# A change to a kernel

A Trainium2 kernel in Tile. Each change is traced through the code before it is run; then its result is given, and at the end why.

## The inputs

The reference program's inputs, by name, type and shape:

~~~text
L0_attn_x: float32 [8, 512, 256]
L0_attn_norm1_w: float32 [256]
L0_attn_norm2_w: float32 [256]
L0_attn_in_proj_w: float32 [1280, 256]
L0_attn_out_proj_w: float32 [256, 256]
L0_attn_fc_w: float32 [1024, 256]
L0_attn_proj_w: float32 [256, 1024]
L0_ffn_gate_w: float32 [8, 256]
L0_ffn_gate_b: float32 [8]
L0_ffn_w1: float32 [8, 256, 1024]
L0_ffn_b1: float32 [8, 1024]
L0_ffn_w3: float32 [8, 256, 1024]
L0_ffn_b3: float32 [8, 1024]
L0_ffn_w2: float32 [8, 512, 256]
L0_ffn_b2: float32 [8, 256]
L0_ffn_sw1: float32 [256, 1024]
L0_ffn_sb1: float32 [1024]
L0_ffn_sw3: float32 [256, 1024]
L0_ffn_sb3: float32 [1024]
L0_ffn_sw2: float32 [512, 256]
L0_ffn_sb2: float32 [256]
L1_attn_Wq: float32 [256, 1024]
L1_attn_Wk: float32 [256, 1024]
L1_attn_Wv: float32 [256, 512]
L1_attn_Wa: float32 [256, 8]
L1_attn_Wb: float32 [256, 8]
L1_attn_Wg: float32 [256, 512]
L1_attn_Wo: float32 [512, 256]
L1_attn_A_log: float32 [8]
L1_attn_dt_bias: float32 [8]
L1_attn_conv_q: float32 [1024, 4]
L1_attn_conv_k: float32 [1024, 4]
L1_attn_conv_v: float32 [512, 4]
L1_attn_o_norm_w: float32 [64]
L1_ffn_Wg: float32 [256, 1]
L1_ffn_Wq: float32 [256, 256]
L1_ffn_Wk: float32 [256, 256]
L1_ffn_Wv: float32 [256, 256]
L1_ffn_Wo: float32 [256, 256]
~~~

## The kernel

This version passes the check below. Parts that the changes do not touch are left out, as marked.

~~~python
import math
from contextlib import ExitStack
import numpy as np
import concourse.bacc as bacc
import concourse.bass as bass
import concourse.tile as tile
from concourse import mybir
from concourse.bass_utils import run_bass_kernel_spmd
from concourse._compat import with_exitstack
from concourse.masks import make_identity
F32 = mybir.dt.float32
R32 = mybir.dt.float32r
U32 = mybir.dt.uint32
# ... lines 14 to 17 left out
PSUM = bass.MemoryType.PSUM
DRAM = bass.MemoryType.DRAM
P = 128
B, T, D = 8, 512, 256
NT = T // P
DK = D // P
RES = 1.0 / math.sqrt(2.0)
E, I2 = 8, 1024
ALPHA, LIMIT = 1.702, 7.0
SLOTS = 256
# ... lines 28 to 31 left out
TILES = (2 * B * T - E) // SLOTS + E
# ... lines 33 to 38 left out
class Pair:
    def __init__(self, pool, shape, name, **kw):
        tag = kw.pop("tag", name)
        self.hi = pool.tile(shape, R32, name=f"{name}_hi", tag=f"{tag}_hi", **kw)
        self.lo = pool.tile(shape, R32, name=f"{name}_lo", tag=f"{tag}_lo", **kw)
    def __getitem__(self, key):
        p = object.__new__(Pair)
        p.hi, p.lo = self.hi[key], self.lo[key]
        return p
@with_exitstack
def block(ctx: ExitStack, tc: tile.TileContext, a: dict, out: bass.AP, parts="ABCD"):
    nc = tc.nc
    V, S, G, TE = nc.vector, nc.scalar, nc.gpsimd, nc.tensor
    const = ctx.enter_context(tc.tile_pool(name="const", bufs=1))
    def cst(shape, name):
        return const.tile(shape, F32, name=name, tag=name)
    ident = cst([P, P], "ident")
    make_identity(nc, ident)
    eps5 = cst([P, 1], "eps5")
    G.memset(eps5, 1e-5)
    eps6 = cst([P, 1], "eps6")
    G.memset(eps6, 1e-6)
    epsf = cst([P, 1], "epsf")
    G.memset(epsf, float(np.finfo(np.float32).eps))
    one = cst([P, 1], "one")
    G.memset(one, 1.0)
    def affine(ap, pattern, base, cm, op=ALU.is_ge, fill=0.0):
        G.affine_select(out=ap, in_=ap, pattern=pattern, compare_op=op, fill=fill, base=base, channel_multiplier=cm)
    def f32(ap):
        return ap.bitcast(F32)
    def products(ps, terms):
        n = 3 * len(terms)
        i = 0
        for l, r in terms:
            for x, y in ((l.hi, r.hi), (l.hi, r.lo), (l.lo, r.hi)):
                TE.matmul(ps, x, y, start=i == 0, stop=i == n - 1)
                i += 1
    def moments(pool, x, n):
        st = pool.tile([P, NT, 6], F32, name=f"st{n}", tag="st")
        mv = pool.tile([P, NT, 2], F32, name=f"mv{n}", tag="mv")
        for t in range(NT):
            V.bn_stats(st[:, t, :], x[:, t, :])
            V.bn_aggr(mv[:, t, :], st[:, t, :])
        return mv
    def seq(ap):
        return ap.rearrange("(t p) d -> p t d", p=P)
    def rows(ap):
        return ap.rearrange("(c p) f -> p c f", p=P)
    dram = ctx.enter_context(tc.tile_pool(name="dram", bufs=1, space=DRAM))
    x1 = [dram.tile([T, D], F32, name=f"x1_{b}") for b in range(B)]
    zs = [dram.tile([SLOTS, D], F32, name=f"zs{n}") for n in range(B * T // SLOTS)]
# ... lines 90 to 249 stand in the diff
    free = [cst([P, E], f"free{n}") for n in range(2)]
    first_slot = cst([P, E], "first_slot")
    G.iota(first_slot, [[CAP, E]], base=0, channel_multiplier=0, allow_small_or_imprecise_dtypes=True)
    V.tensor_copy(free[0], first_slot)
    back = cst([P, E], "back")
    G.iota(back, [[-1, E]], base=E, channel_multiplier=0, allow_small_or_imprecise_dtypes=True)
    gate_w = cst([P, DK, 32], "gate_w")
    nc.scalar.dma_start(gate_w, rows(a["gate_w"]))
    gate_b = cst([P, E], "gate_b")
# ... lines 259 to 261 left out
    affine(below, [[1, P]], -1, -1)
    ones = cst([P, P], "ones")
    G.memset(ones, 1.0)
    def scatter(index, src):
# ... lines 266 to 295 stand in the diff
            return sm.tile([P, n, E], F32, name=f"{tag}{b}", tag=tag)
        sc, bi, pick, s = s3("sc"), s3("bi"), s3("pick"), s3("s")
        top = sm.tile([P, NT], F32, name=f"top{b}", tag="top")
# ... lines 299 to 304 stand in the diff
        V.tensor_add(bi, sc, bc(gate_b, 1, NT))
        for n in range(2):
            o = hot[n][:, b]
            V.tensor_reduce(top, bi, AX.X, ALU.max)
            V.tensor_tensor(pick, bi, bc(top, 2, E), ALU.is_equal)
            V.tensor_mul(pick, pick, bc(back, 1, NT))
            V.tensor_reduce(top, pick, AX.X, ALU.max)
            V.tensor_tensor(o, bc(back, 1, NT), bc(top, 2, E), ALU.is_equal)
            if n == 0:
                V.scalar_tensor_tensor(bi, o, -3e38, bi, ALU.mult, ALU.add)
            V.tensor_mul(pick, o, sc)
            V.tensor_reduce(weight[n][:, b], pick, AX.X, ALU.add)
        own, past = s3("own", NT + 1), s3("past", NT + 1)
        V.memset(own[:, NT], 0.0)
        V.memset(past[:, 0], 0.0)
# ... lines 320 to 325 stand in the diff
        old, new = free[b % 2], free[(b + 1) % 2]
        V.tensor_add(s, ps[:, 0:NT], bc(old, 1, NT))
        V.tensor_add(new, ps[:, NT], old)
        for n in range(2):
            V.tensor_mul(pick, s, hot[n][:, b])
            V.tensor_reduce(slot[n][:, b], pick, AX.X, ALU.add)
            index = sm.tile([P, NT], U32, name=f"index{b}_{n}", tag=f"index{n}")
# ... lines 333 to 354 stand in the diff
        upto = sm.tile([P, E], F32, name="upto", tag="upto")
        V.tensor_tensor_scan(upto, count, count, 0.0, ALU.add, ALU.bypass)
# ... lines 357 to 363 stand in the diff
            h = hot[c].rearrange("p b t e -> p (b t) e")
            V.tensor_mul(pick, h, bc(shift, 1, B * NT))
            V.tensor_reduce(add, pick, AX.X, ALU.add)
            V.tensor_add(add, add, slot[c].rearrange("p b t -> p (b t)"))
# ... lines 368 to 376 stand in the diff
        V.tensor_scalar(which[:, 0], which[:, 0], E - 1.0, None, ALU.min)
        V.tensor_scalar(which[:, 2], done[:, :, E - 1], -1.0, 1.0, ALU.mult, ALU.add)
        V.tensor_mul(done, done, bc(count[0:1], 1, TILES))
        V.tensor_reduce(which[:, 1], done, AX.X, ALU.add)
        V.tensor_sub(which[:, 1], num[:, :, 0], which[:, 1])
        V.tensor_mul(which[:, 1], which[:, 1], which[:, 2])
        V.tensor_scalar(which[:, 2], which[:, 0], float(CAP), None, ALU.mult)
        V.scalar_tensor_tensor(which[:, 1], which[:, 1], float(SLOTS), which[:, 2], ALU.mult, ALU.add)
# ... lines 385 to 390 stand in the diff
            ring = cx.enter_context(tc.tile_pool(name="b_ring", bufs=2))
            tk = cx.enter_context(tc.tile_pool(name="b_tk", bufs=2))
            p1 = cx.enter_context(tc.tile_pool(name="b_p1", bufs=3, space=PSUM))
            po = cx.enter_context(tc.tile_pool(name="b_po", bufs=2, space=PSUM))
            M = SLOTS // P
            NF = I2 // 2 // P
            PIECE = WCOLS // 5
            ORDER = (2, 3, 0, 1, 4)
            class Weights:
                def __init__(self, pool, nm, src, b2, bufs=1):
# ... lines 401 to 405 left out
                    for n in ORDER:
                        self.raw[n] = ring.tile([P, PIECE], F32, name=f"raw{nm}_{n}", tag="raw", bufs=5)
                        nc.sync.dma_start(self.raw[n], src[:, n * PIECE : (n + 1) * PIECE])
                    self.parts = [Pair(pool, [P, PIECE], f"w{nm}_{n}", tag=f"w{n}") for n in range(5)]
                def split(self, n):
                    w = self.parts[n]
                    if n % 2:
                        S.copy(w.hi, self.raw[n])
                    else:
                        V.tensor_copy(w.hi, self.raw[n])
                    (V if n == 4 else G).tensor_sub(w.lo, self.raw[n], f32(w.hi))
                def inner(self, m, k, f):
                    return self.parts[2 * m + k][:, f * P : (f + 1) * P]
                def outer(self, f):
                    return self.parts[4][:, f * D : (f + 1) * D]
            class Unit:
# ... lines 422 to 425 left out
                def turn(self):
                    self.xT = xT = Pair(tk, [P, DK, SLOTS], f"xT{self.nm}", tag="xT")
                    pt = po.tile([P, DK, SLOTS], F32, name=f"pt{self.nm}", tag="po")
                    for c in range(DK):
                        for t in range(M):
                            TE.transpose(pt[:, c, t * P : (t + 1) * P], self.x[:, t, c * P : (c + 1) * P], ident)
                    S.copy(xT.hi, pt)
                    V.tensor_sub(xT.lo, pt, f32(xT.hi))
                def inner(self):
                    nm, w, xT = self.nm, self.w, self.xT
                    self.h = h = Pair(tk, [P, NF, SLOTS], f"h{nm}", tag="h")
                    for f in range(0, NF, 2):
# ... lines 438 to 457 left out
                        V.tensor_sub(h.lo[:, f : f + 2], g, f32(h.hi[:, f : f + 2]))
                        yield
                def outer(self):
                    nm, w, h = self.nm, self.w, self.h
                    y = tk.tile([P, M, D], F32, name=f"y{nm}", tag="y")
                    ps = po.tile([P, M, D], F32, name=f"py{nm}", tag="po")
                    for t in range(M):
                        products(ps[:, t], [(h[:, f, t * P : (t + 1) * P], w.outer(f)) for f in range(NF)])
                    V.scalar_tensor_tensor(y, ps, 1.0 / ALPHA, bc(w.b2, 1, M), ALU.mult, ALU.add)
                    nc.scalar.dma_start(seq(self.dst), y)
# ... lines 468 to 475 stand in the diff
                    u = Unit(nm, zs[n], ys[n])
                    u.w = shared
                    return u
                e = nc.sync.value_load(table[0:1, 0, n : n + 1], min_val=0, max_val=E - 1)
                at = nc.sync.value_load(table[0:1, 1, n : n + 1], min_val=0, max_val=E * CAP - SLOTS)
                u = Unit(nm, slots[bass.ds(at, SLOTS), :], ye[n * SLOTS : (n + 1) * SLOTS, :])
                u.w = Weights(ring, nm, a["expert"][bass.ds(e, 1)].rearrange("e p c -> p (e c)"), a["b2"][bass.ds(e, 1)].rearrange("e d -> (e d)").partition_broadcast(P), 4)
                return u
            AHEAD = 3
            U = {}
            def split(n, parts):
# ... lines 487 to 513 stand in the diff
        y = tk.tile([P, NT, D], F32, name=f"ysh{b}", tag="ysh")
        m = SLOTS // P
        for n in range(T // SLOTS):
            nc.sync.dma_start(y[:, n * m : (n + 1) * m, :], seq(ys[b * T // SLOTS + n]))
        G.tensor_add(x, x, y)
        for t in range(NT):
            for n in range(2):
                g = tk.tile([P, D], F32, name=f"got{b}_{t}_{n}", tag="got", bufs=8)
                i = b * NT + t
                G.indirect_dma_start(g, None, ye, bass.IndirectOffsetOnAxis(ap=row[n][:, i : i + 1], axis=0))
# ... lines 524 to 533 left out
    dec = cst([P, 3, B, NT, H1], "dec")
# ... lines 535 to 548 left out
    def decayed(b, t, what, ld, at, bufs, lds=2):
# ... lines 550 to 557 left out
    def load_keys(b, t, src, tag, ld, bufs=2, n=H1):
# ... lines 559 to 561 left out
    def gram_operands(b, t, ld, at, bufs, lds=2):
# ... lines 563 to 574 left out
    def substitute_(b, at, engine, tags=("A", "W")):
# ... lines 576 to 590 left out
    def projections(row):
        with ExitStack() as cx:
            wp = cx.enter_context(tc.tile_pool(name="c_w", bufs=1))
# ... lines 594 to 598 left out
            with tc.tile_pool(name="c_raw", bufs=2) as rp:
                for dst, n in ((wk, "gWk"), (wv, "gWv"), (wq, "gWq"), (wg, "gWg"), (wab, "gWab")):
                    for c in range(DK):
                        raw = rp.tile([P, dst.hi.shape[-1]], F32, name=f"raw{n}{c}", tag="raw")
# ... lines 603 to 615 left out
            pick = wp.tile([P, 4, 32], F32, name="pick")
# ... lines 617 to 619 left out
            sm = cx.enter_context(tc.tile_pool(name="c_sm", bufs=2))
            tk = cx.enter_context(tc.tile_pool(name="c_tk", bufs=2))
            ch = cx.enter_context(tc.tile_pool(name="c_ch", bufs=3))
# ... lines 623 to 651 left out
                ps = po.tile([P, 3, BG, NT, H1], F32, name=f"pdec{n}", tag="po")
# ... lines 653 to 656 left out
                pt = po.tile([P, P], F32, name=f"pal{n}", tag="po")
# ... lines 658 to 675 left out
                    return pm.tile(shape, F32, name=name, tag="pm")
# ... lines 677 to 690 left out
            def prepare(b):
                x = combine(b, row, tk)
                nc.sync.dma_start(seq(x2[b]), x)
                mv = moments(sm, x, f"c{b}")
                rs = sm.tile([P, NT], F32, name=f"crs{b}", tag="crs")
                S.activation(rs, mv[:, :, 1], AF.Sqrt, bias=eps5)
                V.reciprocal(rs, rs)
                z = tk.tile([P, NT, D], F32, name=f"cz{b}", tag="z")
                for t in range(NT):
                    V.tensor_scalar(z[:, t, :], x[:, t, :], mv[:, t, 0:1], rs[:, t : t + 1], ALU.subtract, ALU.mult)
                XT[b] = xT = Pair(tk, [P, DK, T], f"cxT{b}", tag="xT", bufs=3)
                for c in range(DK):
                    pt = pm.tile([P, T], F32, name=f"cpt{b}_{c}", tag="pm")
                    for t in range(NT):
                        TE.transpose(pt[:, t * P : (t + 1) * P], z[:, t, c * P : (c + 1) * P], ident)
                    S.copy(xT.hi[:, c], pt)
                    V.tensor_sub(xT.lo[:, c], pt, f32(xT.hi[:, c]))
            def project(b):
                xT = XT.pop(b)
                ps = po.tile([32, T], F32, name=f"pab{b}", tag="po")
# ... lines 711 to 714 left out
                    pab = po.tile([P, NT, 32], F32, name=f"pabt{b}", tag="po")
# ... lines 716 to 721 left out
                ss = pn.tile([P, T], F32, name=f"pss{b}", tag="pn")
# ... lines 723 to 727 left out
                    ps = pm.tile([P, T], F32, name=f"pc{b}_{at}_{n}", tag="pm")
# ... lines 729 to 754 left out
                    ps = pm.tile([P, H1, VD], F32, name=f"pg{b}_{t}", tag="pm")
# ... lines 756 to 775 left out
                    pt = pm.tile([P, NT, 4, 32], F32, name=f"psst{b}", tag="pm")
# ... lines 777 to 798 left out
        mv = sm.tile([P, 2], F32, name=f"smv{b}_{t}", tag="smv")
        V.bn_stats(st, x)
        V.bn_aggr(mv, st)
        rs = sm.tile([P, 1], F32, name=f"srs{b}_{t}", tag="srs")
# ... lines 803 to 807 left out
        V.scalar_tensor_tensor(tmp, z, 1.0, gate_row, ALU.mult, ALU.mult, accum_out=logit[:, b, t : t + 1])
# ... lines 809 to 817 left out
        ps = pp.tile([BG * NT, P], F32, name=f"pgates{n}", tag="pp")
# ... lines 819 to 827 left out
            lo = wp.tile([P, NT, H1, 64], F32, name="lo")
# ... lines 829 to 836 left out
                return pp.tile(shape, F32, name=name, tag="pp")
# ... lines 838 to 1011 left out
            def go(*gens):
                for g in gens:
                    next(g, None)
# ... lines 1015 to 1087 left out
    def chosen_attention(load_x):
        with ExitStack() as cx:
# ... lines 1090 to 1092 left out
            sm = cx.enter_context(tc.tile_pool(name="d_sm", bufs=3))
            tk = cx.enter_context(tc.tile_pool(name="d_tk", bufs=2))
            pp = cx.enter_context(tc.tile_pool(name="d_pp", bufs=2, space=PSUM))
            px = cx.enter_context(tc.tile_pool(name="d_px", bufs=4, space=PSUM))
            pv = cx.enter_context(tc.tile_pool(name="d_pv", bufs=2, space=PSUM))
# ... lines 1098 to 1119 left out
                row = tk.tile([P, T], F32, name=f"row{b}", tag="row", bufs=1)
# ... lines 1121 to 1139 left out
                place_ = sm.tile([P, NT], U32, name=f"place{b}", tag="place")
# ... lines 1141 to 1155 left out
                pt = pp.tile([P, DK, C1], F32, name=f"pcz{b}", tag="pp")
# ... lines 1157 to 1163 left out
                    ps = pp.tile([P, 2, C1], F32, name=f"pqk{b}_{n}", tag="pp")
# ... lines 1165 to 1174 left out
                ps = pp.tile([P, NS, D], F32, name=f"pv{b}", tag="pp")
# ... lines 1176 to 1193 left out
                    pt = pp.tile([H2, P], F32, name=f"pmx{b}_{s}", tag="pp")
# ... lines 1195 to 1202 left out
            def attend(b):
# ... lines 1204 to 1206 left out
                po = None
                for g in range(4):
                    if g % 2 == 0:
                        po = pv.tile([P, 2, C1], F32, name=f"po{b}_{g}", tag="pv")
# ... lines 1211 to 1236 left out
                    pt = pp.tile([P, H2, 32], F32, name=f"pto{b}_{s}", tag="pp")
# ... lines 1238 to 1242 left out
                pt = pp.tile([P, DK, C1], F32, name=f"pto{b}", tag="pp")
# ... lines 1244 to 1250 left out
                ps = pp.tile([P, NS, D], F32, name=f"pwo{b}", tag="pp")
# ... lines 1252 to 1280 left out
            for i, (f, start, steps) in enumerate(plan):
                for b in range(B):
                    for n in steps:
                        turns.setdefault(start + 8 * b + n, []).append((i, f, b))
            gens = {}
            for turn in sorted(turns):
                for _, f, b in sorted(turns[turn], key=lambda s: s[0]):
                    if (f, b) not in gens:
                        gens[f, b] = f(b)
                    next(gens[f, b])
                if turn == -21:
                    open_gates(1, sm, pp)
                    for dst, n in ((wq, "mWq"), (wk, "mWk"), (wv, "mWv"), (wo, "mWo")):
# ... lines 1294 to 1301 stand in the diff
            tk = cx.enter_context(tc.tile_pool(name="a_tk", bufs=2))
            pm = cx.enter_context(tc.tile_pool(name="a_pm", bufs=6, space=PSUM))
# ... lines 1304 to 1317 stand in the diff
                x = combine(b, row, tk)
                nc.sync.dma_start(seq(out[b]), x)
        return
    if "C" in parts:
        if "B" not in parts:
            def combine(b, row, tk):
                x = tk.tile([P, NT, D], F32, name=f"x{b}", tag="x")
# ... lines 1325 to 1331 stand in the diff
        if "C" not in parts:
            with ExitStack() as cx:
                sm = cx.enter_context(tc.tile_pool(name="t_sm", bufs=2))
                for b in range(B):
                    for t in range(NT):
                        x = sm.tile([P, D], F32, name=f"tx{b}{t}", tag="x")
                        nc.sync.dma_start(x, a["x"][b, t * P : (t + 1) * P, :])
                        for _ in score(b, t, x, sm, sm):
                            pass
                with tc.tile_pool(name="t_pp", bufs=2, space=PSUM) as pp:
                    open_gates(0, sm, pp)
        with tc.manual_schedule(engines={mybir.EngineType.PE, mybir.EngineType.DVE, mybir.EngineType.Activation, mybir.EngineType.SP}):
          chosen_attention(lambda b, x: nc.sync.dma_start(x, seq(x3[b] if "C" in parts else a["x"][b])))
    else:
        with tc.tile_pool(name="c_x", bufs=2) as tk:
# ... lines 1347 to 1350 left out
def layout(i):
# ... lines 1352 to 1354 left out
    def split(w):
        return np.concatenate([w[..., ::2], w[..., 1::2]], -1)
# ... lines 1357 to 1386 left out
~~~

## The check

Each version is built for the chip and then run in the instruction-level simulator with its race detector on. The run must end, and the outputs must be finite and agree with the reference within bounds. A version can fail by a data race, a semaphore race, a deadlock, NaN or inf, wrong values, a read of memory that it has not written, or a refusal by the build. The simulator fills memory that was never written with NaN and refuses most reads of bytes that still belong to an earlier tile. Tile gives a tile its slot at its first write; tiles of one tag take their slots in the order in which the code first writes them, while other ready work may be reordered; a deadlock over slots is found when the kernel is built. The race detector takes semaphore waits and drains, with what follows from them, as order. Queue order serves between TensorE's matmuls and transposes, except in the row-tile case below; on another engine it does not order a compute instruction's write after an earlier compute instruction's read, whatever the distance. It also counts as data races, when nothing orders them, two engines on one PSUM bank and 32-partition quadrant, reads included; two matmuls from different row tiles of one tiling mode into one bank and quadrant; and two Pool instructions in which different Q7 cores both read or both write the same 16 partitions, the cores being counted from each operand's start partition. A wait on an engine's compute instruction covers its earlier compute instructions. Most reads of SBUF or PSUM bytes last written under another tensor's name are refused, padding included.

## Change 1, to the kernel above

~~~diff
--- before.py
+++ after.py
@@ -90,160 +90,6 @@
     ys = [dram.tile([SLOTS, D], F32, name=f"ys{n}") for n in range(B * T // SLOTS)]
     slots = dram.tile([E * CAP, D], F32, name="slots")
     ye = dram.tile([TILES * SLOTS, D], F32, name="ye")
-    def first_block():
-        with ExitStack() as cx:
-            wp = cx.enter_context(tc.tile_pool(name="a_w", bufs=1))
-            win = Pair(wp, [P, 5, DK, D], "win")
-            wout = Pair(wp, [P, DK, D], "wout")
-            fc = Pair(wp, [P, 4, DK, D], "fc")
-            pj = Pair(wp, [P, 8, D], "pj")
-            nw = wp.tile([P, 2, DK], F32, name="nw")
-            nc.scalar.dma_start(nw, a["norm_w"])
-            with tc.tile_pool(name="a_raw", bufs=3) as rp:
-                def prepare(dst, src, norm):
-                    raw = rp.tile([P, DK, D], F32, name="raw", tag="raw")
-                    nc.sync.dma_start(raw, src)
-                    if norm is not None:
-                        for c in range(DK):
-                            S.activation(raw[:, c, :], raw[:, c, :], AF.Copy, scale=nw[:, norm, c : c + 1])
-                    V.tensor_copy(dst.hi, raw)
-                    G.tensor_sub(dst.lo, raw, f32(dst.hi))
-                for n in range(5):
-                    prepare(win[:, n], rows(a["in_proj"][:, n * D : (n + 1) * D]), 0)
-                prepare(wout, rows(a["out_proj"]), None)
-                for n in range(4):
-                    prepare(fc[:, n], rows(a["fc"][:, n * D : (n + 1) * D]), 1)
-                for n in range(4):
-                    prepare(pj[:, 2 * n : 2 * n + 2], rows(a["proj"][n * D : (n + 1) * D, :]), None)
-            heads = wp.tile([P, P], F32, name="heads")
-            G.memset(heads, 1.0 / 16)
-            hv = heads.rearrange("p (h c) -> p h c", c=16)
-            affine(hv, [[-16, 8], [0, 16]], 0, 1)
-            affine(hv, [[16, 8], [0, 16]], 15, -1)
-            first = [wp.tile([P, T], F32, name=f"first{n}") for n in range(2)]
-            for f in first:
-                G.memset(f, 0.0)
-            sm = cx.enter_context(tc.tile_pool(name="a_sm", bufs=3))
-            tk = cx.enter_context(tc.tile_pool(name="a_tk", bufs=2))
-            ch = cx.enter_context(tc.tile_pool(name="a_ch", bufs=2))
-            big = cx.enter_context(tc.tile_pool(name="a_big", bufs=1))
-            pm = cx.enter_context(tc.tile_pool(name="a_pm", bufs=6, space=PSUM))
-            po = cx.enter_context(tc.tile_pool(name="a_po", bufs=2, space=PSUM))
-            def turn(src, n):
-                dst = Pair(tk, [P, DK, T], f"hT{n}", tag="hT")
-                for c in range(DK):
-                    pt = pm.tile([P, T], F32, name=f"pt{n}_{c}", tag="pm")
-                    for t in range(NT):
-                        TE.transpose(pt[:, t * P : (t + 1) * P], src[:, t, c * P : (c + 1) * P], ident)
-                    S.copy(dst.hi[:, c], pt)
-                    V.tensor_sub(dst.lo[:, c], pt, f32(dst.hi[:, c]))
-                return dst
-            X, Z, H, Y = {}, {}, {}, {}
-            def start(b):
-                X[b] = x = tk.tile([P, NT, D], F32, name=f"x{b}", tag="x", bufs=3)
-                nc.sync.dma_start(x, seq(a["x"][b]))
-                mv = moments(sm, x, f"a{b}")
-                rs = sm.tile([P, 2, NT], F32, name=f"rs{b}", tag="rs")
-                V.tensor_scalar(rs[:, 0, :], mv[:, :, 1], 1e-5, None, ALU.add)
-                V.scalar_tensor_tensor(rs[:, 1, :], rs[:, 0, :], 1e-6, mv[:, :, 1], ALU.mult, ALU.add)
-                S.activation(rs, rs, AF.Sqrt)
-                V.reciprocal(rs, rs)
-                Z[b] = z = tk.tile([P, NT, D], F32, name=f"z{b}", tag="z")
-                h = tk.tile([P, NT, D], F32, name=f"h{b}", tag="h")
-                for t in range(NT):
-                    V.tensor_scalar(h[:, t, :], x[:, t, :], mv[:, t, 0:1], rs[:, 1, t : t + 1], ALU.subtract, ALU.mult)
-                    V.tensor_scalar(z[:, t, :], x[:, t, :], mv[:, t, 0:1], rs[:, 0, t : t + 1], ALU.subtract, ALU.mult)
-                H[b] = h
-            def mix(b):
-                hT = turn(H.pop(b), f"a{b}")
-                Y[b] = y = Pair(ch, [P, DK, T], f"y{b}", tag="y")
-                for c in range(DK):
-                    def project(which):
-                        ps = pm.tile([P, T], F32, name=f"pp{b}_{c}_{which}", tag="pm")
-                        products(ps, [(win[:, which, k, c * P : (c + 1) * P], hT[:, k]) for k in range(DK)])
-                        return ps
-                    def chan(tag):
-                        return ch.tile([P, T], F32, name=f"{tag}{b}_{c}", tag=tag)
-                    qp = project(0)
-                    q, r = chan("q"), chan("r")
-                    S.activation(r, qp, AF.Square)
-                    S.copy(q, qp)
-                    ap_ = project(3)
-                    dec = chan("a")
-                    S.activation(dec, ap_, AF.Tanh, scale=0.5, bias=one)
-                    V.tensor_scalar(dec, dec, 0.5, 0.5, ALU.mult, ALU.add)
-                    V.tensor_scalar(dec, dec, 0.6, 0.9995, ALU.max, ALU.min)
-                    kp = project(1)
-                    u = chan("k")
-                    S.activation(u, kp, AF.Tanh)
-                    vp = project(2)
-                    v = chan("v")
-                    S.copy(v, vp)
-                    G.tensor_mul(u, u, v)
-                    ms = pm.tile([P, T], F32, name=f"ms{b}_{c}", tag="pm")
-                    TE.matmul(ms, heads, r, start=True, stop=True)
-                    gp = project(4)
-                    g = chan("g")
-                    S.activation(g, gp, AF.Tanh, scale=0.5)
-                    S.activation(r, ms, AF.Sqrt, bias=epsf)
-                    f = first[c]
-                    V.tensor_copy(f[:, ::64], dec[:, ::64])
-                    pre = chan("pre")
-                    V.tensor_tensor_scan(pre, dec, f, 0.0, ALU.mult, ALU.max)
-                    V.scalar_tensor_tensor(u, pre, 1e-6, u, ALU.min, ALU.mult)
-                    V.tensor_tensor_scan(pre, dec, u, 0.0, ALU.mult, ALU.add)
-                    V.reciprocal(r, r)
-                    G.tensor_mul(q, q, r)
-                    V.scalar_tensor_tensor(q, q, 1e6, pre, ALU.mult, ALU.mult)
-                    G.tensor_sub(q, q, v)
-                    V.scalar_tensor_tensor(q, g, 1.0, q, ALU.add, ALU.mult)
-                    V.scalar_tensor_tensor(q, q, 0.5, v, ALU.mult, ALU.add)
-                    S.copy(y.hi[:, c], q)
-                    G.tensor_sub(y.lo[:, c], q, f32(y.hi[:, c]))
-            def join(b):
-                z, y = Z[b], Y.pop(b)
-                for t in range(NT):
-                    ps = po.tile([P, D], F32, name=f"po{b}_{t}", tag="po")
-                    products(ps, [(y[:, k, t * P : (t + 1) * P], wout[:, k]) for k in range(DK)])
-                    V.scalar_tensor_tensor(z[:, t, :], ps, RES, z[:, t, :], ALU.mult, ALU.add)
-                h = tk.tile([P, NT, D], F32, name=f"h2{b}", tag="h")
-                ss = sm.tile([P, NT], F32, name=f"ss{b}", tag="ss")
-                for t in range(NT):
-                    S.activation(h[:, t, :], z[:, t, :], AF.Square, accum_out=ss[:, t : t + 1])
-                S.activation(ss, ss, AF.Sqrt, bias=eps6, scale=1.0 / D)
-                V.reciprocal(ss, ss)
-                for t in range(NT):
-                    V.tensor_scalar(h[:, t, :], z[:, t, :], ss[:, t : t + 1], None, ALU.mult)
-                G.tensor_add(X[b], X[b], z)
-                H[b] = h
-            def feed(b):
-                x = X[b]
-                hT = turn(H.pop(b), f"m{b}")
-                sT = Pair(big, [P, 8, T], f"sT{b}", tag="sT")
-                for f in range(8):
-                    ps = pm.tile([P, T], F32, name=f"pf{b}_{f}", tag="pm")
-                    n, m = f // 2, f % 2 * P
-                    products(ps, [(fc[:, n, k, m : m + P], hT[:, k]) for k in range(DK)])
-                    s = ch.tile([P, T], F32, name=f"s{b}_{f}", tag="s")
-                    S.activation(s, ps, AF.Silu)
-                    S.copy(sT.hi[:, f], s)
-                    (V if f % 2 else G).tensor_sub(sT.lo[:, f], s, f32(sT.hi[:, f]))
-                for t in range(NT):
-                    ps = po.tile([P, D], F32, name=f"pq{b}_{t}", tag="po")
-                    products(ps, [(sT[:, f, t * P : (t + 1) * P], pj[:, f]) for f in range(8)])
-                    V.scalar_tensor_tensor(x[:, t, :], ps, RES, x[:, t, :], ALU.mult, ALU.add)
-            start(0)
-            for b in range(B + 2):
-                if b < B:
-                    mix(b)
-                if 0 < b <= B:
-                    feed(b - 1)
-                if b > 1:
-                    route(b - 2, X.pop(b - 2), sm, tk, pm)
-                if b < B - 1:
-                    start(b + 1)
-                if b < B:
-                    join(b)
     slot = [cst([P, B, NT], f"slot{n}") for n in range(2)]
     weight = [cst([P, B, NT], f"weight{n}") for n in range(2)]
     hot = [cst([P, B, NT, E], f"hot{n}") for n in range(2)]
@@ -266,30 +112,27 @@
         i = G.indirect_dma_start(slots, bass.IndirectOffsetOnAxis(ap=index, axis=0), src, None).ins
         tc.declare_no_dep(i, group="slots", reason="no slot is written twice")
         tc.add_to_no_dep_group("slots", i)
-    def route(b, x, sm, tk, pm):
-        nc.sync.dma_start(seq(x1[b]), x)
-        mv = moments(sm, x, f"b{b}")
-        rs = sm.tile([P, NT], F32, name=f"brs{b}", tag="brs")
-        S.activation(rs, mv[:, :, 1], AF.Sqrt, bias=eps5)
-        V.reciprocal(rs, rs)
-        z = tk.tile([P, NT, D], F32, name=f"bz{b}", tag="z")
+    def route(b, x, mv, rs, sm, tk, pm):
+        z = x
         for t in range(NT):
             V.tensor_scalar(z[:, t, :], x[:, t, :], mv[:, t, 0:1], rs[:, t : t + 1], ALU.subtract, ALU.mult)
         for n in range(T // SLOTS):
             m = SLOTS // P
             nc.sync.dma_start(seq(zs[b * T // SLOTS + n]), z[:, n * m : (n + 1) * m, :])
-        zT = tk.tile([P, DK, T], F32, name=f"bzT{b}", tag="zT", bufs=1)
+        zT = tk.tile([P, DK, T], F32, name=f"bzT{b}", tag="zT")
         for c in range(DK):
             pt = pm.tile([P, T], F32, name=f"pbz{b}_{c}", tag="pm")
             for t in range(NT):
                 TE.transpose(pt[:, t * P : (t + 1) * P], z[:, t, c * P : (c + 1) * P], ident)
             S.copy(zT[:, c, :], pt)
+        yield
         pl = pm.tile([P, P], F32, name=f"pl{b}", tag="pm")
         for t in range(NT):
             for k in range(DK):
                 TE.matmul(pl[32 * t : 32 * t + 32, :], gate_w[:, k, :], zT[:, k, t * P : (t + 1) * P], start=k == 0, stop=k == DK - 1, tile_position=(0, 32 * t))
         lg = sm.tile([P, P], F32, name=f"lg{b}", tag="lg")
         S.copy(lg, pl)
+        yield
         pl = pm.tile([P, NT, 32], F32, name=f"plt{b}", tag="pm")
         TE.transpose(pl, lg, ident)
         def s3(tag, n=NT):
@@ -299,6 +142,7 @@
         V.tensor_reduce(top, pl[:, :, 0:E], AX.X, ALU.max)
         V.tensor_sub(sc, pl[:, :, 0:E], bc(top, 2, E))
         S.activation(sc, sc, AF.Exp)
+        yield
         V.tensor_reduce(top, sc, AX.X, ALU.add)
         V.reciprocal(top, top)
         V.tensor_mul(sc, sc, bc(top, 2, E))
@@ -320,6 +164,7 @@
         V.tensor_add(own[:, 0:NT], hot[0][:, b], hot[1][:, b])
         for t in range(NT):
             V.tensor_add(past[:, t + 1], past[:, t], own[:, t])
+        yield
         ps = pm.tile([P, NT + 1, E], F32, name=f"psl{b}", tag="pm")
         TE.matmul(ps, below, own, start=True, stop=False)
         TE.matmul(ps, ones, past, start=False, stop=True)
@@ -333,22 +178,24 @@
             V.tensor_copy(index, slot[n][:, b])
             for t in range(NT):
                 scatter(index[:, t : t + 1], z[:, t, :])
-    def place(sm):
+        yield
+    padi = const.tile([P, 2, E], U32, name="padi")
+    def fill(pool):
+        zero = pool.tile([P, D], F32, name="zero", tag="y")
+        V.memset(zero, 0.0)
+        for n in range(2):
+            for e in range(E):
+                scatter(padi[:, n, e : e + 1], zero)
+    def place(sm, ch):
         last = free[B % 2]
-        zero = sm.tile([P, D], F32, name="zero", tag="zero")
-        V.memset(zero, 0.0)
         pad = sm.tile([P, 2, E], F32, name="pad", tag="pad")
         G.iota(pad, [[P, 2], [0, E]], base=0, channel_multiplier=1, allow_small_or_imprecise_dtypes=True)
         V.tensor_add(pad, pad, bc(last, 1, 2))
-        padi = sm.tile([P, 2, E], U32, name="padi", tag="padi")
         V.tensor_copy(padi, pad)
-        for n in range(2):
-            for e in range(E):
-                scatter(padi[:, n, e : e + 1], zero)
         n = B * T // SLOTS
         count = sm.tile([P, E], F32, name="count", tag="count")
         V.tensor_sub(count, last, first_slot)
-        step = sm.tile([P, E, n], F32, name="step", tag="step")
+        step = ch.tile([P, E, n], F32, name="step", tag="k")
         G.iota(step, [[0, E], [SLOTS, n]], base=0, channel_multiplier=0, allow_small_or_imprecise_dtypes=True)
         V.tensor_tensor(step, bc(count, 2, n), step, ALU.is_gt)
         V.tensor_reduce(count, step, AX.X, ALU.add)
@@ -357,7 +204,7 @@
         shift = sm.tile([P, E], F32, name="shift", tag="shift")
         V.tensor_sub(shift, upto, count)
         V.scalar_tensor_tensor(shift, shift, float(SLOTS), first_slot, ALU.mult, ALU.subtract)
-        pick = sm.tile([P, B * NT, E], F32, name="pick2", tag="pick2")
+        pick = ch.tile([P, B * NT, E], F32, name="pick2", tag="a")
         add = sm.tile([P, B * NT], F32, name="add", tag="add")
         row = []
         for c in range(2):
@@ -368,9 +215,9 @@
             r = const.tile([P, B * NT], U32, name=f"row{c}", tag=f"row{c}")
             V.tensor_copy(r, add)
             row.append(r)
-        num = sm.tile([1, TILES, E], F32, name="num", tag="num")
+        num = ch.tile([1, TILES, E], F32, name="num", tag="q")
         G.iota(num, [[1, TILES], [0, E]], base=0, channel_multiplier=0, allow_small_or_imprecise_dtypes=True)
-        done = sm.tile([1, TILES, E], F32, name="done", tag="done")
+        done = ch.tile([1, TILES, E], F32, name="done", tag="r")
         V.tensor_tensor(done, num, bc(upto[0:1], 1, TILES), ALU.is_ge)
         which = sm.tile([1, 3, TILES], F32, name="which", tag="which")
         V.tensor_reduce(which[:, 0], done, AX.X, ALU.add)
@@ -385,6 +232,249 @@
         table = const.tile([1, 2, TILES], I32, name="table")
         V.tensor_copy(table, which[:, 0:2])
         return row, table
+    def first_block():
+        with ExitStack() as cx:
+            wp = cx.enter_context(tc.tile_pool(name="a_w", bufs=1))
+            win = Pair(wp, [P, 5, DK, D], "win")
+            wout = Pair(wp, [P, DK, D], "wout")
+            fc = Pair(wp, [P, 4, DK, D], "fc")
+            pj = Pair(wp, [P, 8, D], "pj")
+            nw = wp.tile([P, 2, DK], F32, name="nw")
+            heads = wp.tile([P, P], F32, name="heads")
+            first = [wp.tile([P, T], F32, name=f"first{n}") for n in range(2)]
+            sm = cx.enter_context(tc.tile_pool(name="a_sm", bufs=3))
+            tk = cx.enter_context(tc.tile_pool(name="a_tk", bufs=1))
+            ch = cx.enter_context(tc.tile_pool(name="a_ch", bufs=2))
+            pm = cx.enter_context(tc.tile_pool(name="a_pm", bufs=4, space=PSUM))
+            pn = cx.enter_context(tc.tile_pool(name="a_pn", bufs=2, space=PSUM))
+            po = cx.enter_context(tc.tile_pool(name="a_po", bufs=2, space=PSUM))
+            def load(b):
+                X[b] = x = tk.tile([P, NT, D], F32, name=f"x{b}", tag="x", bufs=6)
+                nc.sync.dma_start(x, seq(a["x"][b]))
+            raws = [tk.tile([P, 8, DK, D], F32, name=f"raw_{n}", tag=f"sT_{n}") for n in ("hi", "lo")]
+            def fetch(n, src):
+                nc.sync.dma_start(raws[n // 8][:, n % 8], src)
+            def prepare(dst, n, norm):
+                raw = raws[n // 8][:, n % 8]
+                if norm is not None:
+                    for c in range(DK):
+                        S.activation(raw[:, c, :], raw[:, c, :], AF.Copy, scale=nw[:, norm, c : c + 1])
+                V.tensor_copy(dst.hi, raw)
+                (V if n % 2 else G).tensor_sub(dst.lo, raw, f32(dst.hi))
+            def turn(src, n):
+                dst = Pair(tk, [P, DK, T], f"hT{n}", tag="hT")
+                for c in range(DK):
+                    pt = pm.tile([P, T], F32, name=f"pt{n}_{c}", tag="pm")
+                    for t in range(NT):
+                        TE.transpose(pt[:, t * P : (t + 1) * P], src[:, t, c * P : (c + 1) * P], ident)
+                    S.copy(dst.hi[:, c], pt)
+                    V.tensor_sub(dst.lo[:, c], pt, f32(dst.hi[:, c]))
+                return dst
+            X, Z, H, Y, MV, RS, HT, CH, SS, ST, BRS = ({} for _ in range(11))
+            def stats(b):
+                MV[b] = mv = moments(sm, X[b], f"a{b}")
+                RS[b] = rs = sm.tile([P, 2, NT], F32, name=f"rs{b}", tag="rs")
+                V.tensor_scalar(rs[:, 0, :], mv[:, :, 1], 1e-5, None, ALU.add)
+                V.scalar_tensor_tensor(rs[:, 1, :], rs[:, 0, :], 1e-6, mv[:, :, 1], ALU.mult, ALU.add)
+            def start(b):
+                x, mv, rs = X[b], MV.pop(b), RS.pop(b)
+                Z[b] = z = tk.tile([P, NT, D], F32, name=f"z{b}", tag="z", bufs=3)
+                H[b] = h = tk.tile([P, NT, D], F32, name=f"h{b}", tag="h")
+                for t in range(NT):
+                    V.tensor_scalar(h[:, t, :], x[:, t, :], mv[:, t, 0:1], rs[:, 1, t : t + 1], ALU.subtract, ALU.mult)
+                for t in range(NT):
+                    V.tensor_scalar(z[:, t, :], x[:, t, :], mv[:, t, 0:1], rs[:, 0, t : t + 1], ALU.subtract, ALU.mult)
+            def mix(b):
+                hT = HT.pop(b)
+                for c in range(DK):
+                    def project(which):
+                        ps = pm.tile([P, T], F32, name=f"pp{b}_{c}_{which}", tag="pm")
+                        products(ps, [(win[:, which, k, c * P : (c + 1) * P], hT[:, k]) for k in range(DK)])
+                        return ps
+                    def chan(tag):
+                        return ch.tile([P, T], F32, name=f"{tag}{b}_{c}", tag=tag)
+                    qp = project(0)
+                    q, r = chan("q"), chan("r")
+                    S.activation(r, qp, AF.Square)
+                    S.copy(q, qp)
+                    ap_ = project(3)
+                    dec = chan("a")
+                    S.activation(dec, ap_, AF.Tanh, scale=0.5, bias=one)
+                    V.tensor_scalar(dec, dec, 0.5, 0.5, ALU.mult, ALU.add)
+                    V.tensor_scalar(dec, dec, 0.6, 0.9995, ALU.max, ALU.min)
+                    f = first[c]
+                    V.tensor_copy(f[:, ::64], dec[:, ::64])
+                    yield
+                    kp = project(1)
+                    u = chan("k")
+                    S.activation(u, kp, AF.Tanh)
+                    vp = project(2)
+                    v = chan("v")
+                    S.copy(v, vp)
+                    G.tensor_mul(u, u, v)
+                    pre = chan("pre")
+                    V.tensor_tensor_scan(pre, dec, f, 0.0, ALU.mult, ALU.max)
+                    yield
+                    ms = pn.tile([P, T], F32, name=f"ms{b}_{c}", tag="pn")
+                    TE.matmul(ms, heads, r, start=True, stop=True)
+                    gp = project(4)
+                    g = chan("g")
+                    S.activation(g, gp, AF.Tanh, scale=0.5)
+                    V.scalar_tensor_tensor(u, pre, 1e-6, u, ALU.min, ALU.mult)
+                    V.tensor_tensor_scan(pre, dec, u, 0.0, ALU.mult, ALU.add)
+                    CH[b, c] = q, r, ms, v, g, pre
+                    yield
+            def roots(b):
+                due = []
+                for c in range(DK):
+                    if (b, c) in CH:
+                        q, r, ms, v, g, pre = CH[b, c]
+                        S.activation(r, ms, AF.Sqrt, bias=epsf)
+                if b - 1 in SS:
+                    ss = SS[b - 1]
+                    S.activation(ss, ss, AF.Sqrt, bias=eps6, scale=1.0 / D)
+                    due.append(ss)
+                if b + 1 in RS:
+                    rs = RS[b + 1]
+                    S.activation(rs, rs, AF.Sqrt)
+                    due.append(rs)
+                if b - 3 in MV:
+                    BRS[b - 3] = rs = sm.tile([P, NT], F32, name=f"brs{b - 3}", tag="brs")
+                    S.activation(rs, MV[b - 3][:, :, 1], AF.Sqrt, bias=eps5)
+                    due.append(rs)
+                for r in due:
+                    V.reciprocal(r, r)
+            def after(b):
+                Y[b] = y = Pair(tk, [P, DK, T], f"y{b}", tag="y")
+                parts_ = [CH.pop((b, c)) for c in range(DK)]
+                for q, r, ms, v, g, pre in parts_:
+                    V.reciprocal(r, r)
+                    G.tensor_mul(q, q, r)
+                    yield
+                for q, r, ms, v, g, pre in parts_:
+                    V.scalar_tensor_tensor(q, q, 1e6, pre, ALU.mult, ALU.mult)
+                    G.tensor_sub(q, q, v)
+                    yield
+                for c, (q, r, ms, v, g, pre) in enumerate(parts_):
+                    V.scalar_tensor_tensor(q, g, 1.0, q, ALU.add, ALU.mult)
+                    V.scalar_tensor_tensor(q, q, 0.5, v, ALU.mult, ALU.add)
+                    S.copy(y.hi[:, c], q)
+                    G.tensor_sub(y.lo[:, c], q, f32(y.hi[:, c]))
+                    yield
+            def join(b):
+                z, y = Z[b], Y.pop(b)
+                SS[b] = ss = sm.tile([P, NT], F32, name=f"ss{b}", tag="ss")
+                junk = ch.tile([P, D], F32, name=f"junk{b}", tag="s")
+                for n in range(0, NT, 2):
+                    ps = po.tile([P, 2, D], F32, name=f"po{b}_{n}", tag="po")
+                    for j in range(2):
+                        products(ps[:, j], [(y[:, k, (n + j) * P : (n + j + 1) * P], wout[:, k]) for k in range(DK)])
+                    V.scalar_tensor_tensor(z[:, n : n + 2, :], ps, RES, z[:, n : n + 2, :], ALU.mult, ALU.add)
+                    for t in range(n, n + 2):
+                        S.activation(junk, z[:, t, :], AF.Square, accum_out=ss[:, t : t + 1])
+                G.tensor_add(X[b], X[b], z)
+            def rescale(b):
+                z, ss = Z[b], SS.pop(b)
+                for t in range(NT):
+                    V.tensor_scalar(z[:, t, :], z[:, t, :], ss[:, t : t + 1], None, ALU.mult)
+            def inner(b):
+                hT = HT.pop(("m", b))
+                ST[b] = sT = Pair(tk, [P, 8, T], f"sT{b}", tag="sT")
+                for f in range(8):
+                    ps = pm.tile([P, T], F32, name=f"pf{b}_{f}", tag="pm")
+                    n, m = f // 2, f % 2 * P
+                    products(ps, [(fc[:, n, k, m : m + P], hT[:, k]) for k in range(DK)])
+                    s = ch.tile([P, T], F32, name=f"s{b}_{f}", tag="s")
+                    S.activation(s, ps, AF.Silu)
+                    S.copy(sT.hi[:, f], s)
+                    (V if f % 2 else G).tensor_sub(sT.lo[:, f], s, f32(sT.hi[:, f]))
+                    yield
+            def outer(b):
+                x, sT = X[b], ST.pop(b)
+                for n in range(0, NT, 2):
+                    ps = po.tile([P, 2, D], F32, name=f"pq{b}_{n}", tag="po")
+                    for j in range(2):
+                        t = n + j
+                        products(ps[:, j], [(sT[:, f, t * P : (t + 1) * P], pj[:, f]) for f in range(8)])
+                    V.scalar_tensor_tensor(x[:, n : n + 2, :], ps, RES, x[:, n : n + 2, :], ALU.mult, ALU.add)
+                    yield
+                nc.sync.dma_start(seq(x1[b]), x)
+                MV[b] = moments(sm, x, f"b{b}")
+                yield
+            def go(*gens):
+                for g in gens:
+                    next(g, None)
+            none = iter(())
+            load(0)
+            nc.scalar.dma_start(nw, a["norm_w"])
+            order = (0, 3, 1, 2, 4)
+            for i, n in enumerate(order):
+                fetch(i, rows(a["in_proj"][:, n * D : (n + 1) * D]))
+            load(1)
+            fetch(5, rows(a["out_proj"]))
+            for n in range(4):
+                fetch(6 + n, rows(a["fc"][:, n * D : (n + 1) * D]))
+            for n in range(4):
+                fetch(10 + n, rows(a["proj"][n * D : (n + 1) * D, :]))
+            stats(0)
+            roots(-1)
+            start(0)
+            for i, n in enumerate(order):
+                prepare(win[:, n], i, 0)
+            HT[0] = turn(H.pop(0), "a0")
+            G.memset(heads, 1.0 / 16)
+            hv = heads.rearrange("p (h c) -> p h c", c=16)
+            affine(hv, [[-16, 8], [0, 16]], 0, 1)
+            affine(hv, [[16, 8], [0, 16]], 15, -1)
+            for f in first:
+                G.memset(f, 0.0)
+            for i in range(B + 4):
+                steps = mix(i) if i < B else none
+                if i + 2 < B:
+                    load(i + 2)
+                go(steps)
+                if i == 0:
+                    prepare(wout, 5, None)
+                if i + 1 < B:
+                    stats(i + 1)
+                go(steps)
+                go(steps)
+                if i == 0:
+                    for n in range(4):
+                        prepare(fc[:, n], 6 + n, 1)
+                for _ in steps:
+                    pass
+                roots(i)
+                if i == 0:
+                    for n in range(4):
+                        prepare(pj[:, 2 * n : 2 * n + 2], 10 + n, None)
+                tail = after(i) if i < B else none
+                out_ = outer(i - 2) if i - 2 in ST else none
+                way = route(i - 3, X.pop(i - 3), MV.pop(i - 3), BRS.pop(i - 3), sm, tk, pm) if i - 3 in BRS else none
+                if i - 1 in SS:
+                    rescale(i - 1)
+                go(tail)
+                go(out_)
+                go(way)
+                go(tail)
+                go(out_)
+                if i - 1 in Z:
+                    HT["m", i - 1] = turn(Z.pop(i - 1), f"m{i - 1}")
+                go(tail)
+                go(out_)
+                in_ = inner(i - 1) if ("m", i - 1) in HT else none
+                go(in_, way, in_, tail)
+                if i + 1 < B:
+                    start(i + 1)
+                go(in_, way, in_, tail, in_, way, in_, tail, in_)
+                if i + 1 < B:
+                    HT[i + 1] = turn(H.pop(i + 1), f"a{i + 1}")
+                go(in_)
+                for _ in way:
+                    pass
+                if i < B:
+                    join(i)
+            return place(sm, ch)
     def experts(row, table):
         with ExitStack() as cx:
             wp = cx.enter_context(tc.tile_pool(name="b_w", bufs=1))
@@ -468,8 +558,6 @@
             before = 8
             order = [("s", n) for n in range(before)] + [("e", n) for n in range(TILES)] + [("s", n) for n in range(before, B * T // SLOTS)]
             shared = Weights(wp, "s", a["expert"][E], a["b2"][E].partition_broadcast(P))
-            for n in ORDER:
-                shared.split(n)
             def unit(kind, n):
                 nm = f"{kind}{n}"
                 if kind == "s":
@@ -487,27 +575,36 @@
                 if n in U and U[n].w is not shared:
                     for p in parts:
                         U[n].w.split(p)
-            for i in range(AHEAD):
-                U[i] = unit(*order[i])
-            U[0].turn()
-            for i in range(len(order)):
-                if i + AHEAD < len(order):
-                    U[i + AHEAD] = unit(*order[i + AHEAD])
-                for s, _ in enumerate(U[i].inner()):
-                    if s == 0:
-                        split(i + 1, (1,))
-                    elif s == 1:
-                        if i + 1 in U:
-                            U[i + 1].turn()
-                    elif s == 3:
-                        if i:
-                            U.pop(i - 1).outer()
-                        split(i + 1, (4,))
-                    elif s == 4:
-                        split(i + 2, (2, 3))
-                    elif s == 5:
-                        split(i + 2, (0,))
-            U.pop(len(order) - 1).outer()
+            def work(span):
+                for i in span:
+                    if i + AHEAD < len(order):
+                        U[i + AHEAD] = unit(*order[i + AHEAD])
+                    for s, _ in enumerate(U[i].inner()):
+                        if s == 0:
+                            split(i + 1, (1,))
+                        elif s == 1:
+                            if i + 1 in U:
+                                U[i + 1].turn()
+                        elif s == 3:
+                            if i:
+                                U.pop(i - 1).outer()
+                            split(i + 1, (4,))
+                        elif s == 4:
+                            split(i + 2, (2, 3))
+                        elif s == 5:
+                            split(i + 2, (0,))
+            most = {ET.SP, ET.PE, ET.Activation, ET.DVE}
+            with tc.manual_schedule(engines=most):
+                for i in range(AHEAD):
+                    U[i] = unit(*order[i])
+                for n in ORDER:
+                    shared.split(n)
+                U[0].turn()
+                fill(tk)
+                work(range(before - 2))
+            with tc.manual_schedule(engines=most | {ET.Pool}):
+                work(range(before - 2, len(order)))
+                U.pop(len(order) - 1).outer()
     def combine(b, row, tk):
         x = tk.tile([P, NT, D], F32, name=f"x{b}", tag="x")
         nc.sync.dma_start(x, seq(x1[b]))
@@ -1294,8 +1391,11 @@
                         weights(dst, n)
                     for n in range(RING):
                         clear(n)
+    ET = mybir.EngineType
+    row = None
     if "A" in parts:
-        first_block()
+        with tc.manual_schedule(engines={ET.SP, ET.PE, ET.Activation, ET.DVE}):
+            row, table = first_block()
     elif "B" in parts:
         with ExitStack() as cx:
             sm = cx.enter_context(tc.tile_pool(name="a_sm", bufs=3))
@@ -1304,14 +1404,16 @@
             for b in range(B):
                 x = tk.tile([P, NT, D], F32, name=f"x{b}", tag="x", bufs=3)
                 nc.sync.dma_start(x, seq(a["x"][b]))
-                route(b, x, sm, tk, pm)
-    row = None
+                nc.sync.dma_start(seq(x1[b]), x)
+                mv = moments(sm, x, f"b{b}")
+                rs = sm.tile([P, NT], F32, name=f"brs{b}", tag="brs")
+                S.activation(rs, mv[:, :, 1], AF.Sqrt, bias=eps5)
+                V.reciprocal(rs, rs)
+                for _ in route(b, x, mv, rs, sm, tk, pm):
+                    pass
+            row, table = place(sm, sm)
     if "B" in parts:
-        with tc.tile_pool(name="a_place", bufs=1) as sm:
-            row, table = place(sm)
-        ET = mybir.EngineType
-        with tc.manual_schedule(engines={ET.SP, ET.PE, ET.Activation, ET.DVE, ET.Pool}):
-            experts(row, table)
+        experts(row, table)
     if parts[-1] == "A" or parts[-1] == "B":
         with tc.tile_pool(name="c_x", bufs=2) as tk:
             for b in range(B):
@@ -1325,7 +1427,6 @@
                 nc.sync.dma_start(x, seq(a["x"][b]))
                 return x
         projections(row)
-        ET = mybir.EngineType
         with tc.manual_schedule(engines={ET.PE, ET.DVE, ET.Activation, ET.Pool, ET.SP}):
             recurrence()
     if "D" in parts:
~~~

### Trace

1. The hunks in diff order.
 - `first_block` is removed from its old position.
 - `route` takes `mv, rs` and sets `z = x`. It becomes a generator, and `zT` loses its `bufs=1`.
 - `place` loses its padding scatters to `fill`, with `padi` in `const`. Its `step`, `pick2`, `num` and `done` use `ch` tags `k`, `a`, `q`, `r`.
 - The new `first_block` is software-pipelined: `tk` bufs 1, PSUM pools 4+2+2, raws under tags `sT_hi`/`sT_lo`.
 - `experts` moves the shared splits, calls `fill(tk)` and uses two manual schedules.
 - At the call site `ET` moves up, the A branch is manual without Pool, and `place` is called in both branches.

2. PSUM. `a_pm` 4, `a_pn` 2 and `a_po` 2 give 8 banks. A `po` tile `[P, 2, D]` is 512 fp32, exactly 2 KiB. Does the second `products(ps[:, j])` with `start` harm the first? The Trainium skill's PSUM page says `first_mm` clears bits over the bank, not data. Group j=0 has finished accumulating, so its sums remain.

3. SBUF, per partition. Old `tk` was x 12288, z 8192, h 8192, hT 16384, bz 8192, zT 4096, which is 57344. Old `ch` with y was 49152 and `big` 32768, so 139264 in all. New `tk` is x 24576, z 12288, h 4096, hT 8192, y 8192, sT 32768, zT 4096, which is 94208. New `ch` is 32768, so 126976. The weights are unchanged, and `sm` gains only `place`'s small tiles. The total shrinks.

4. Raws. `fetch` numbers run 0 to 13, so `raws[0]` holds 0..7 and `raws[1]` rows 0..5. Rows 6 and 7 stay unwritten, and no `prepare` goes past `10 + n` = 13. Both raws and `sT` take 8·512·4 = 16384 bytes. The first `sT` write is in `inner(0)` at i=1, after the last `prepare(pj...)` at i=0. The slot passes on in program order.

5. Dictionary trips.
 - Before the loop `stats(0)` fills MV[0] and RS[0]. `roots(-1)` finds only RS[0], and `start(0)` pops both.
 - i=0: `roots(0)` takes CH (0,0), (0,1) and RS[1]. `after(0)`, `start(1)` and `join(0)` follow.
 - i=1: SS[0] is rooted and rescaled, z0 is turned, and `inner(0)` runs.
 - i=2: `outer(0)` runs its three steps, stores `x1[0]` and sets MV[0].
 - i=3: `roots(3)` sets BRS[0], and `route(0)` runs.
 - i=10 routes block 7; i=11 finds nothing. The range `B + 4` = 12 covers all eight blocks.
 MV's two uses of one key are separated by the pop in `start`.

6. Generator counts. `after` has six yields: three `go(tail)` plus 1 and 2 more in the lists make six, so `y.lo` for c=1 is written before `join`. `mix` has six yields. Three `go(steps)` and the drain loop finish it before `roots(i)`. `outer` needs three calls and gets three. `route` gets four calls plus a drain.

7. Does `hT` with one buffer deadlock? `inner` is called twice in the first list and five times in the second, so f=0..6 are done. Then `HT[i + 1] = turn(...)` is traced, and only afterwards does `go(in_)` issue f=7, which still reads the old `hT`.
 - ACT's `S.copy(dst.hi[:, c], pt)` therefore waits for PE's later f=7 matmuls.
 - PE's order is transposes pt0, transposes pt1, then f=7. The transposes need no `hT`; they take two `pm` slots.
 - f=7 needs a third slot out of four. Its candidates, such as pf5's, are freed by Silu reads that precede the copies on ACT.
 - Those Silu writes need tag `s` slots (2), freed by earlier copies and subtractions.
 PE reaches f=7 without help from ACT's waiting copy, the old `hT` is released, and the copy goes on. There is no cycle.

8. Other `hT` change: `turn(Z.pop(i-1), ...)` replaces `a{i}`, whose last reader is `project(4)` for c=1 in `mix(i)`, already traced. Tag `h`: `start(i+1)` writes after `turn` of block i in the previous trip.

9. `x` with six buffers. At i, `load(i + 2)` wants the slot of block i−4, whose scatters were traced at trip i−1. Blocks i−3 to i+1 hold the other five. For i=4, x6 replaces x0, routed at i=3. SP waits on Pool DMAs that depend only on earlier work.

10. `z = x` in place. Is `x1[b]` stored before the overwrite? `nc.sync.dma_start(seq(x1[b]), x)` is in `outer`, one trip before, and the tracked write-after-read holds the DVE write. `mv` was computed from x there too. The scatters and zs stores read the normalised value, as required.

11. `sm` lifetimes. The `mv` order is a(i+1), b(i−2), a(i+2), b(i−1). b(i−2) is last read in `route`'s first step at i+1, before b(i−1) is created, so three buffers suffice. The ch tags `q`, `r`, `v`, `g` and `pre`, with two buffers, hold c=0 and c=1 through `after`, before the next `mix`.

12. `place`'s borrowed tags. `step` has 128 elements, `pick2` 256, and `num` and `done` 39·8 = 312, all within 512. Each is written in full by iota or an ALU op before it is read. Row and table stay in `const`.

13. `fill`. `padi` is written by `V.tensor_copy(padi, pad)` in `place`, before experts. The zero tile is memset under tag `y`, and only its own columns are read. Its slot returns after 16 scatters, which wait for nothing later. Do expert reads of `slots` come after? Order index 8 is the first "e". `unit` creates it when i+3 = 8, i = 5, inside `work(range(6))` and after `fill(tk)`. The DRAM dependency then orders the load behind the scatters; the no-dep group covers only scatters among themselves.

14. Experts' boundary. `before - 2` = 6, so U[6], U[7] and U[8] exist before the second span. `split(8, (2, 3))` falls at i=6. Shared splits come after three x loads and before `U[0].turn()`, and the five raw slots are freed before U[8]'s weights need them. Expert raws follow the same order 2, 3, 0, 1, 4.

15. Names. `ET` is assigned before `first_block` and `experts` run; `row = None` precedes both branches. `fill` as an `affine` parameter does not clash. Whether a left-out line uses one of the new outer names cannot be seen.

16. Weighing. The riskiest new access is the single-buffer `hT` written by `turn` while f=7 is still untraced. It closes because PE issues pt0, pt1 and pf7 within four `pm` slots without needing that copy. The remaining accesses have their writers before their readers, and space falls. A pass is forecast; residual doubt lies in slot handling under the manual schedule.

Verdict before the run: it passes the check (chance of passing: 84 in 100).

### Result

The version passed the check.

## Why change 1 passed

A near version deadlocked:

~~~text
DeadlockException: Deadlock detected!
Tile raw0_493 (needed by I-494, InstDMACopy from kernel.py::256) is waiting for a slot of tag 'q' of pool 'a_ch' (bufs=2); all of that tag's slots are held by q0_0_341, q0_1_439.
If the tiles on a line above must be live at the same time, raise bufs= for their tag or give some of them another tag.
  line 1474, in kernel: with tile.TileContext(nc) as tc:
~~~

From that version to this one (the hunks that bear on the fault; 2 others are left out):

~~~diff
--- before.py
+++ after.py
@@ -252,7 +252,9 @@
                 X[b] = x = tk.tile([P, NT, D], F32, name=f"x{b}", tag="x", bufs=6)
                 nc.sync.dma_start(x, seq(a["x"][b]))
-            def prepare(dst, src, norm, n):
-                raw = ch.tile([P, DK, D], F32, name=f"raw{n}", tag=("q", "r", "a", "k")[n % 4])
-                nc.sync.dma_start(raw, src)
+            raws = [tk.tile([P, 8, DK, D], F32, name=f"raw_{n}", tag=f"sT_{n}") for n in ("hi", "lo")]
+            def fetch(n, src):
+                nc.sync.dma_start(raws[n // 8][:, n % 8], src)
+            def prepare(dst, n, norm):
+                raw = raws[n // 8][:, n % 8]
                 if norm is not None:
                     for c in range(DK):
@@ -406,10 +408,18 @@
             load(0)
             nc.scalar.dma_start(nw, a["norm_w"])
+            order = (0, 3, 1, 2, 4)
+            for i, n in enumerate(order):
+                fetch(i, rows(a["in_proj"][:, n * D : (n + 1) * D]))
+            load(1)
+            fetch(5, rows(a["out_proj"]))
+            for n in range(4):
+                fetch(6 + n, rows(a["fc"][:, n * D : (n + 1) * D]))
+            for n in range(4):
+                fetch(10 + n, rows(a["proj"][n * D : (n + 1) * D, :]))
             stats(0)
-            load(1)
-            for n in (0, 3, 1, 2, 4):
-                prepare(win[:, n], rows(a["in_proj"][:, n * D : (n + 1) * D]), 0, n)
             roots(-1)
             start(0)
+            for i, n in enumerate(order):
+                prepare(win[:, n], i, 0)
             HT[0] = turn(H.pop(0), "a0")
             G.memset(heads, 1.0 / 16)
@@ -438,5 +448,5 @@
                 if i == 0:
                     for n in range(4):
-                        prepare(pj[:, 2 * n : 2 * n + 2], rows(a["proj"][n * D : (n + 1) * D, :]), None, n)
+                        prepare(pj[:, 2 * n : 2 * n + 2], 10 + n, None)
                 tail = after(i) if i < B else none
                 out_ = outer(i - 2) if i - 2 in ST else none
~~~

The change could most easily have broken at the weight staging in `first_block`. In the near version `prepare` took `raw` from the pool `ch`, with tag `("q", "r", "a", "k")[n % 4]`, so `raw0` competed for tag `q`. The message says both slots of that tag, bufs=2, were held by `q0_0_341` and `q0_1_439`. The request that stuck is likely `prepare(pj[:, 2 * n : 2 * n + 2], ..., None, n)` with n=0, because `raw0_493` is numbered after `q0_1_439`. `mix(0)` has finished by then, but `after(0)`, which holds the last readers of both q tiles, is traced later. Under `manual_schedule` the DVE copy of `raw` stands on its queue before the DVE instructions of `after(0)` on which those readers depend, so neither side can move.

The passing version stages through `raws`, under the tags `sT_hi` and `sT_lo`, and fetches numbers 0 to 13 into their rows, eight in the first tile and six in the second. Those tags are next written in `inner(0)` at i=1, after the last `prepare` at i=0. Neither of these two slots is asked for while its holder waits on later code. The deciding rule comes from the message: a tile waits for a slot of its tag until a holder is released.

On a chip. No chip run of this version is shown, and a pass in the simulator leaves that open.

The trace in hindsight. The forecast was right. Step 4 decided it: `raws` keeps the tags of `sT`, whose first later write is at i=1. Step 11 covers the other side, that the two buffers of the `ch` tag `q` stay held for c=0 and c=1 through `after`. Step 3 is false in its old figures: the old `bz` tile has `tag="z"` in the same pool as `z`, so its 8192 bytes are counted twice, and the old `tk` is 49152 and the old total 131072. Its conclusion stands, since 126976 is still smaller. The other recounts agree: 126976 bytes, 14 fetches, six yields in `mix` and `after`, 39 tiles, 16 scatters. The riskiest access named, `hT` in step 7, closes as argued, but the near version's failure lay in the staging slots. The pass settles the doubt about slots under the manual schedule and step 15's open question about names. Step 14's "three x loads" rests on left-out lines of `Unit`.

To carry over. When weight staging shares a pool tag with pipelined tiles under a manual schedule, list which tiles hold that tag's slots at each staging write, and where they hold all of them, check that their last readers do not depend on work that stands behind the staging on an ordered queue.
